# A change to a kernel

A Trainium2 kernel in raw Bass. Each change is traced through the code before it is run; then its result is given, and at the end why.

## The inputs

From the reference program:

~~~python
kernel_name = 'mk_metaformer_d1_conv_nhwc256_r2_303303'
~~~

The reference program's inputs, by name, type and shape:

~~~text
x: float32 [1, 64, 128, 128]
L0_conv_ln_w: float32 [64, 128, 128]
L0_conv_ln_b: float32 [64, 128, 128]
L0_conv_wq: float32 [128, 64]
L0_conv_wk: float32 [128, 64]
L0_conv_wv: float32 [128, 64]
L0_conv_wb: float32 [4, 64]
L0_conv_wg_w: float32 [128, 64]
L0_conv_wg_b: float32 [128]
L0_conv_wrep_w: float32 [64, 128]
L0_conv_wrep_b: float32 [64]
L0_ffn_Wg: float32 [128, 8]
L0_ffn_bg: float32 [8]
L0_ffn_W1: float32 [8, 128, 512]
L0_ffn_b1: float32 [8, 512]
L0_ffn_W2: float32 [8, 512, 128]
L0_ffn_b2: float32 [8, 128]
~~~

## The kernel

This version passes the check below. Parts that the changes do not touch are left out, as marked.

~~~python
from contextlib import ExitStack
import concourse.bass as bass
from concourse import mybir
P = 128
F32 = mybir.dt.float32
F32R = mybir.dt.float32r
F16 = mybir.dt.float16
I32 = mybir.dt.int32
ALU = mybir.AluOpType
ACT = mybir.ActivationFunctionType
AX_X = mybir.AxisListType.X
RSQRT_SEED = float(0x5F3759DF)
BIG = 3.0e38
class Chain:
    def __init__(self, engine, sem):
        self.engine, self.sem, self.count = engine, sem, 0
    def link(self, instruction):
        self.count += 1
        instruction.then_inc(self.sem, 1)
        self.engine.wait_ge(self.sem, self.count)
def wait(engine, sem, value):
    if isinstance(value, int) and value <= 0:
        return
    engine.wait_ge(sem, value)
# ... lines 25 to 32 left out
def build(nc, x, ln_w, ln_b, wq, wk, wv, wb, wg_w, wg_b, wrep_w, wrep_b, Wg, bg, W1, b1, W2, b2, out):
    _, C, H, W = x.shape
# ... lines 35 to 37 left out
    HALF = H // 2
    R = 4
    UNITS = H // R
    NQ = R * W
    ROWSTATS = 6
    CH = 4
    CR = HALF // CH
    E, _, HID = W1.shape
    HB = HID // P
    TOKENS = C * H
    TILE = 256
    TILES = 2 * TOKENS // TILE + E - 1
    SLOTS = TILES * TILE
    ROW = W + 4
# ... lines 52 to 54 left out
    with ExitStack() as ctx:
# ... lines 56 to 61 left out
        xt = sb("xt", [P, HALF, W])
# ... lines 63 to 65 left out
        ones = sb("ones", [P, P])
# ... lines 67 to 74 left out
        gstat = sb("gstat", [P, 8])
# ... lines 76 to 80 left out
        ebits = sb("ebits", [P, 4], I32)
        ebits2 = sb("ebits2", [P, 4], I32)
# ... lines 83 to 89 left out
        w_raw = [lnw_sb, lnb_sb]
        b1_sb = sb("b1_sb", [P, E, HB])
        b2_row = sb("b2_row", [1, E * P])
        wg_sb = sb("wg_sb", [P, E])
        bgate_row = sb("bgate_row", [1, E])
        wsq = sb("wsq", [P, 2])
        hscale = sb("hscale", [P, 4])
        inv_hscale = sb("inv_hscale", [P, 4])
        y_scale = sb("y_scale", [P, 1])
        order8 = sb("order8", [P, E])
        before = sb("before", [P, P])
# ... lines 101 to 111 left out
        b1_sq = sb("b1_sq", [P, E * HB])
        b1_sum = sb("b1_sum", [P, 1])
# ... lines 114 to 155 left out
        pay = sbm("pay", [P, HALF, ROW])
        w_h = [sbm(f"w{n}_h", [P, E, HB, P], F16) for n in (1, 2)]
        w_l = [sbm(f"w{n}_l", [P, E, HB, P], F16) for n in (1, 2)]
        b2_parts = sbm("b2_parts", [1, E, HB, P], F32R)
        ones_x = sbm("ones_x", [1, P], F32R)
# ... lines 161 to 170 left out
        weight = [sbm(f"weight{k}", [P, HALF]) for k in range(2)]
# ... lines 172 to 182 left out
        yin = w_raw
# ... lines 184 to 187 left out
        A = psum("A")
        B = psum("B")
# ... lines 190 to 226 left out
        res_done = sem("res_done")
# ... lines 228 to 239 left out
        ffn_in = sem("ffn_in")
        small_in = sem("small_in")
        wsq_ready = sem("wsq_ready")
        b1_summing = sem("b1_summing")
        b1_summed = sem("b1_summed")
        dve_step2 = sem("dve_step2")
        wsq_summed = sem("wsq_summed")
        hscale_ready = sem("hscale_ready")
        w_high = sem("w_high")
        w_split = sem("w_split")
# ... lines 250 to 279 left out
        y_added = sem("y_added")
# ... lines 281 to 287 left out
        def chunk(c):
            return slice(c * CR, (c + 1) * CR)
        block = ctx.enter_context(nc.Block())
        FIRST = 6
        LAST = UNITS + 3
        def attention_steps(step, engine):
            for s in range(FIRST):
                step(s, s % 2)
            with engine.Fori(FIRST // 2, UNITS // 2) as g:
                step(2 * g, 0)
                step(2 * g + 1, 1)
            for s in range(UNITS, LAST):
                step(s, s % 2)
        def unit(s, p, delay, operation, *args):
            u = s - delay
            if not isinstance(u, int) or 0 <= u < UNITS:
                operation(u, (p + delay) % 2, *args)
        def rows(u, p):
            if isinstance(u, int):
# ... lines 307 to 322 stand in the diff
        def tile_stages(s):
            if not isinstance(s, int):
                return True, True, True, True
            return s + 1 < TILES, 0 <= s < TILES, 1 <= s <= TILES, s >= 2
        def tile_at(t):
            return slice(t, t + 1) if isinstance(t, int) else bass.ds(t, 1)
        def expert_of(engine, table, t, step):
            return engine.value_load(table[0:1, tile_at(t)], min_val=0, max_val=(E - 1) * step)
        GROUPS = HALF // R
        def group_steps(engine, step):
            step(0, 0)
            step(1, 1)
            with engine.Fori(1, GROUPS // 2) as g:
# ... lines 336 to 345 stand in the diff
            chain.link(nc.vector.tensor_scalar(mean[:, k], mean[:, k], 0.5, None, ALU.mult))
            chain.link(nc.vector.tensor_tensor(tmp_a[:, k], me, mo, ALU.subtract))
            chain.link(nc.vector.scalar_tensor_tensor(tmp_a[:, k], tmp_a[:, k], 0.25, tmp_a[:, k], ALU.mult, ALU.mult))
            chain.link(nc.vector.tensor_tensor(tmp_b[:, k], ve, vo, ALU.add))
            chain.link(nc.vector.scalar_tensor_tensor(var[:, k], tmp_b[:, k], 1.0 / W, tmp_a[:, k], ALU.mult, ALU.add))
            chain.link(nc.vector.tensor_scalar(rstd2[:, k], var[:, k], eps, None, ALU.add))
            rsqrt(nc, chain, rstd[:, k], rstd2[:, k], tmp_a[:, k], tmp_b[:, k])
        def power_of_two(chain, scale, square, bits, bits2):
            chain.link(nc.vector.tensor_scalar(bits, square.bitcast(I32), 23, None, ALU.arith_shift_right))
            chain.link(nc.vector.tensor_scalar(bits2, bits, -125.0, None, ALU.add))
            chain.link(nc.vector.tensor_scalar(bits, bits2, 1, None, ALU.arith_shift_right))
            chain.link(nc.vector.tensor_scalar(bits2, bits, -1.0, 141.0, ALU.mult, ALU.add))
            chain.link(nc.vector.tensor_scalar(scale.bitcast(I32), bits2, 23, None, ALU.arith_shift_left))
        @block.sync
        def _(sp):
            for c in range(CH):
                for f in range(2):
                    sp.dma_start(xt[f * C:(f + 1) * C, chunk(c), :], xv[f, :, chunk(c), :]).then_inc(x_in[c], 16)
# ... lines 364 to 371 left out
            sp.wait_ge(bias_copied, HALF // R)
# ... lines 373 to 377 left out
            sp.dma_start(w_raw[0][:].rearrange("p a r w -> p (a r w)").rearrange("p (e h) -> p e h", e=E),
                         W1.rearrange("e d h -> d e h")).then_inc(ffn_in, 16)
            sp.dma_start(w_raw[1][:].rearrange("p a r w -> p (a r w)").rearrange("p (e b d) -> p e b d", e=E, b=HB),
                         W2.rearrange("e (b p) d -> p e b d", p=P)).then_inc(ffn_in, 16)
            for e in range(E):
                sp.dma_start(b1_sb[:, e, :], b1[e].rearrange("(b p) -> p b", p=P),
                             allow_slow_non_contiguous=True).then_inc(small_in, 16)
            sp.dma_start(b2_row[:], b2.rearrange("(o e) d -> o (e d)", o=1)).then_inc(small_in, 16)
            sp.dma_start(wg_sb[:], Wg).then_inc(small_in, 16)
            sp.dma_start(bgate_row[:], bg.rearrange("(o e) -> o e", o=1)).then_inc(small_in, 16)
# ... lines 388 to 402 left out
            for p in range(2):
                sp.wait_ge(y_sent[p], 32 * ((TILES + 1 - p) // 2))
            ev = expert_out[0:2 * TOKENS].rearrange("(s c f i) w -> s f c i w", s=2, f=2, i=HALF)
            for c in range(CH):
                wait(sp, y_added, c - 1)
                for f in range(2):
                    for k in range(2):
                        sp.dma_start(yin[c % 2][f * C:(f + 1) * C, k], ev[k, f, :, chunk(c), :]).then_inc(y_in[c % 2], 16)
            for c in range(CH):
                sp.wait_ge(y_added, c + 1)
                for f in range(2):
                    sp.dma_start(outv[f, :, chunk(c), :], xt[f * C:(f + 1) * C, chunk(c), :]).then_inc(stored, 16)
            sp.wait_ge(stored, 32 * CH)
        @block.gpsimd
        def _(pool):
# ... lines 418 to 442 left out
            nc.gpsimd.memset(blank[:, W + 1:W + 2], float(NOWHERE)).then_inc(const_ready, 1)
            def copy_x1(u, p):
                if p == 0:
                    wait(pool, xs_ready, u)
                    nc.gpsimd.tensor_copy(xf[:].rearrange("p (r w) -> p r w", w=W), x1[:, rows(u, 0), :]).then_inc(xf_ready, 1)
            def low_x(u, p):
# ... lines 449 to 452 left out
                nc.gpsimd.tensor_tensor(xs[p][lo], xf[hi], xs[p][hi], ALU.subtract).then_inc(xs_ready, 1)
            def gate(u, p, half):
                pool.wait_ge(norm_done, 2 * u + half + 1)
                if half == 0:
                    wait(pool, ogt_full, u - 1)
                    pool.wait_ge(xs_ready, min(u + 3, UNITS) if isinstance(u, int) else u + 3)
                k = slice(2 * half, 2 * half + 2)
                nc.gpsimd.tensor_tensor(og[p][:, k, :], gt[p][:, k, :], on[half][:], ALU.mult).then_inc(og_part, 1)
                pool.wait_ge(og_part, 2 * u + half + 1)
                nc.gpsimd.tensor_tensor(og[p][:, k, :], og[p][:, k, :], on[half][:], ALU.add).then_inc(og_ready, 1)
            def step(s, p):
                unit(s, p, 0, copy_x1)
                unit(s, p, 3, gate, 0)
                unit(s, p, 3, gate, 1)
                unit(s, p, 0, low_x)
# ... lines 468 to 470 left out
            for k in range(2):
                pool.wait_ge(meta_ready, k + 1)
                for i in range(HALF):
                    pool.indirect_dma_start(routed, bass.IndirectOffsetOnAxis(ap=pos[k][:, i:i + 1], axis=0),
                                            pay[:, i, :], None).then_inc(scattered[k], 16)
# ... lines 476 to 488 left out
        def _(act):
            for c in range(CH):
                if c >= 2:
                    act.wait_ge(lnw_used, c - 1)
                for f in range(2):
                    act.dma_start(lnw_sb[f * C:(f + 1) * C, c % 2], lwv[f, :, chunk(c), :]).then_inc(lnw_in[c % 2], 16)
                if c < 2:
                    for f in range(2):
                        act.dma_start(lnb_sb[f * C:(f + 1) * C, c % 2], lbv[f, :, chunk(c), :]).then_inc(lnb_in[c % 2], 16)
            chain = Chain(act, act_step)
            act.wait_ge(w_in, 12 * 16)
            nc.scalar.activation(wrep_ordered[:].rearrange("o (h c) -> o h c", h=NH),
                                 wrep_raw[:].rearrange("o (c h) -> o h c", h=NH), ACT.Copy).then_inc(wrep_reordered, 1)
            for n in range(3):
                chain.link(nc.scalar.activation(square_junk[:, 0:C], wraw[:, n, 0, :], ACT.Square,
                                                accum_out=sums[:, n:n + 1]))
            for c in range(CH):
                act.wait_ge(x1_ready, c + 1)
                if c + 2 < CH:
                    for f in range(2):
                        act.dma_start(lnb_sb[f * C:(f + 1) * C, c % 2], lbv[f, :, chunk(c + 2), :]).then_inc(lnb_in[c % 2], 16)
# ... lines 510 to 517 left out
                for n in range(c * (CR // R), (c + 1) * (CR // R)):
                    act.wait_ge(bias_done, n + 1)
                    nc.scalar.activation(bias_rows[:, n * NQ:(n + 1) * NQ], S[n % 4][0:2 * NH, :], ACT.Copy).then_inc(bias_copied, 1)
            def high_x(u, p):
# ... lines 522 to 524 left out
                nc.scalar.activation(xs[p][hi], xf[hi], ACT.Copy).then_inc(xs_high, 1)
            def high_qk(u, p, n):
# ... lines 527 to 529 left out
                nc.scalar.activation(qk[n][0][p][:], A[:], ACT.Copy).then_inc(qk_high, 1)
            def gate_and_high_v(u, p, half):
                act.wait_ge(vg_full, 2 * u + half + 1)
                wait(act, og_ready, 2 * (u - 2) + half + 1)
                av = A[:].rearrange("p (r s c) -> p r s c", r=2, s=2)
                nc.scalar.activation(gt[p][:, 2 * half:2 * half + 2, :], av[:, :, 1, :], ACT.Tanh, scale=0.5)
                nc.scalar.activation(vh[p][:, 2 * half:2 * half + 2, :, 0:D],
                                     av[:, :, 0, :].rearrange("p r (h d) -> p r h d", d=D), ACT.Copy).then_inc(vg_high, 1)
            def high_p(u, p, i):
                act.wait_ge(pt_full, 4 * u + i + 1)
                wait(act, pv_done, 4 * u + i - 1)
                nc.scalar.activation(ph[i % 2][:], PT[i % 2][:], ACT.Copy).then_inc(ph_ready, 1)
            def exponentials(u, p, h):
                act.wait_ge(logits_ready, 4 * u + h + 1)
                for i in range(R):
                    last = nc.scalar.activation(L[p][:, h, i, :], L[p][:, h, i, :], ACT.Exp, scale=-1.0,
                                                bias=lmin[p][:, h * R + i:h * R + i + 1])
                last.then_inc(exp_done, 1)
            def high_og(u, p):
                act.wait_ge(ogt_full, u + 1)
                wait(act, oproj_done, u)
                nc.scalar.activation(ogT_h[:], B[:], ACT.Copy).then_inc(ogt_high, 1)
            def step(s, p):
                unit(s, p, 2, exponentials, 3)
                unit(s, p, 1, gate_and_high_v, 0)
                unit(s, p, 2, high_p, 0)
                unit(s, p, 0, high_x)
                unit(s, p, 2, high_p, 1)
                unit(s, p, 1, gate_and_high_v, 1)
                unit(s, p, 3, high_og)
                unit(s, p, 1, exponentials, 0)
                unit(s, p, 0, high_qk, 0)
                unit(s, p, 1, exponentials, 1)
                unit(s, p, 0, high_qk, 1)
                unit(s, p, 2, high_p, 2)
# ... lines 565 to 584 stand in the diff
                nc.scalar.activation(stage[p][:], pay[:, bass.ds(g * R, R), 0:W], ACT.Copy).then_inc(staged, 1)
            def copy_transposed(g, p):
                act.wait_ge(stage_T, g + 1)
                wait(act, lg_full, g - 1)
                nc.scalar.activation(xnT[p][:], PT[p][:], ACT.Copy).then_inc(xnT_ready, 1)
            def step(s, p):
                if not isinstance(s, int) or s < GROUPS:
                    stage_rows(s, p)
                if not isinstance(s, int) or s >= 1:
                    copy_transposed(s - 1, 1 - p)
# ... lines 595 to 600 stand in the diff
                    t, p = s + 1, 1 - q
                    act.wait_ge(fxT_full, t + 1)
                    nc.scalar.activation(fx_h[p][:], AB[p][:, 0:TILE], ACT.Copy).then_inc(fx_high, 1)
                if first:
                    t, p = s, q
                    e = expert_of(act, b1_at, s, HB)
                    for pair in range(2):
                        act.wait_ge(h_full, 2 * t + pair + 1)
                        for k in range(2):
                            b = 2 * pair + k
                            last = nc.scalar.activation(hf[p][:, b, :], S[2 * p + pair][:, k * TILE:(k + 1) * TILE], ACT.Gelu,
                                                        scale=inv_hscale[:, 0:1], bias=b1_flat[:, bass.ds(e + b, 1)])
                        last.then_inc(gelu_done, 1)
                if weighting:
                    t, p = s - 2, q
                    wait(act, y_sent[p], (t // 2) * 32 if isinstance(t, int) else (t - p) * 16)
                    act.wait_ge(y_full, t + 1)
                    for k in range(2):
                        last = nc.scalar.activation(yo[p][:, k, :], PT[p][:, k * P:(k + 1) * P], ACT.Copy,
                                                    scale=meta[:, tile_at(t), k, 0:1])
                    last.then_inc(y_ready, 1)
            act.wait_ge(table_ready, 1)
            act.wait_ge(small_in, 16 * (E + 3))
            tile_steps(act, tile_step)
        @block.vector
        def _(dve):
# ... lines 627 to 633 stand in the diff
                                                   ALU.subtract, ALU.mult)
                chain.link(last)
                dve.wait_ge(lnw_in[c % 2], 32 * (c // 2 + 1))
                nc.vector.tensor_tensor(x1[:, k, :], x1[:, k, :], lnw_sb[:, c % 2], ALU.mult).then_inc(lnw_used, 1)
            chain.link(nc.vector.tensor_tensor(tmp_a[:], rstd[:], rstd[:], ALU.mult))
            chain.link(nc.vector.tensor_tensor(tmp_b[:], tmp_a[:], var[:], ALU.mult))
            nc.vector.tensor_reduce(gstat[:, 0:1], tmp_b[:], AX_X, ALU.add).then_inc(rowvar_ready, 1)
# ... lines 641 to 644 left out
            chain.link(nc.vector.tensor_tensor(bg_l[:], bg_f[:], bg_h[:], ALU.subtract))
            chain.link(nc.vector.tensor_copy(ones_r[:], ones[:]))
            dve.wait_ge(rowvar_summed, 1)
            chain.link(nc.vector.tensor_scalar(gstat[:, 1:2], B[:, 0:1], 1.0 / (P * HALF), 1e-5, ALU.mult, ALU.add))
            rsqrt(nc, chain, grstd[:], gstat[:, 1:2], gtmp[:, 0:1], gtmp2[:, 0:1])
            dve.wait_ge(lnw_used, CH)
            for c in range(CH):
                k = chunk(c)
                dve.wait_ge(lnb_in[c % 2], 32 * (c // 2 + 1))
                nc.vector.scalar_tensor_tensor(x1[:, k, :], x1[:, k, :], grstd[:, 0:1], lnb_sb[:, c % 2],
                                               ALU.mult, ALU.add).then_inc(x1_ready, 1)
            dve.wait_ge(squares_ready, 1)
            nc.vector.tensor_reduce(sums[:, 3:4], xsq[:], AX_X, ALU.add).then_inc(sums_ready, 1)
            dve.wait_ge(squares_summed, 1)
            chain.link(nc.vector.tensor_copy(gstat[:, 0:4], B[:, 0:4]))
            chain.link(nc.vector.tensor_scalar(gstat[:, 4:7], gstat[:, 0:3], gstat[:, 3:4], 1e-30, ALU.mult, ALU.max))
            power_of_two(chain, scales[:, 0:3], gstat[:, 4:7], ebits[:, 0:3], ebits2[:, 0:3])
            chain.link(nc.vector.reciprocal(inv_scales[:, 0:3], scales[:, 0:3]))
            chain.link(nc.vector.tensor_scalar(bias_scale[:], scales[:, 0:1], scales[:, 1:2], float(D) ** 0.5, ALU.mult, ALU.mult))
            chain.link(nc.vector.tensor_scalar(logit_scale[:], inv_scales[:, 0:1], inv_scales[:, 1:2], -float(D) ** -0.5, ALU.mult, ALU.mult))
            dve.wait_ge(w_transposed, 1)
            for n in range(3):
                last = nc.vector.tensor_scalar(w4[:, n, :], PT[0][:, n * P:(n + 1) * P], scales[:, n:n + 1], None, ALU.mult)
            chain.link(nc.vector.tensor_copy(w4[:, 3, :], PT[0][:, 3 * P:4 * P]))
            chain.link(nc.vector.tensor_copy(w4h[:], w4[:]))
            for f in range(2):
                k = slice(f * C, (f + 1) * C)
                last = nc.vector.tensor_tensor(w4l[k, f], w4[k], w4h[k], ALU.subtract)
# ... lines 673 to 681 left out
            chain.link(nc.vector.tensor_scalar(biasN[:], biasN[:], bias_scale[:, 0:1], None, ALU.mult))
            def low_qk(u, p, n):
                dve.wait_ge(qk_high, 2 * u + n + 1)
                nc.vector.tensor_tensor(qk[n][1][p][:], A[:], qk[n][0][p][:], ALU.subtract).then_inc(qk_low, 1)
            def low_v(u, p, half):
                dve.wait_ge(vg_high, 2 * u + half + 1)
                av = A[:].rearrange("p (r s c) -> p r s c", r=2, s=2)
                nc.vector.tensor_tensor(vl[p][:, 2 * half:2 * half + 2, :, 0:D],
                                        av[:, :, 0, :].rearrange("p r (h d) -> p r h d", d=D),
                                        vh[p][:, 2 * half:2 * half + 2, :, 0:D], ALU.subtract).then_inc(vg_low, 1)
            def low_p(u, p, i):
                dve.wait_ge(ph_ready, 4 * u + i + 1)
                nc.vector.tensor_tensor(pl[i % 2][:], PT[i % 2][:], ph[i % 2][:], ALU.subtract).then_inc(pl_ready, 1)
            def logits(u, p, h):
# ... lines 696 to 700 left out
                for i in range(R):
                    last = nc.vector.tensor_tensor_reduce(
                        out=L[p][:, h, i, :], in0=S[h][:, i * P:(i + 1) * P], in1=biasN[:, h, :],
                        scale=logit_scale[:, 0:1], scalar=BIG, op0=ALU.add, op1=ALU.min,
                        accum_out=lmin[p][:, h * R + i:h * R + i + 1])
                last.then_inc(logits_ready, 1)
            def normalise(u, p, half):
                dve.wait_ge(pv_done, 4 * u + 2 * half + 2)
                ov = B[:, 0:2 * NH * (D + 1)].rearrange("p (r h d) -> p r h d", r=2, h=NH)
                wait(dve, og_ready, 2 * u + half - 1)
                nc.vector.reciprocal(rden[half][:], ov[:, :, :, D]).then_inc(rden_ready, 1)
                dve.wait_ge(rden_ready, 2 * u + half + 1)
                nc.vector.tensor_tensor(on[half][:].rearrange("p r (h d) -> p r h d", d=D), ov[:, :, :, 0:D],
                                        rden[half][:].unsqueeze(3).broadcast_to([P, 2, NH, D]), ALU.mult).then_inc(norm_done, 1)
            def low_og(u, p):
                dve.wait_ge(ogt_high, u + 1)
                nc.vector.tensor_tensor(ogT_l[:], B[:], ogT_h[:], ALU.subtract).then_inc(ogt_low, 1)
            def residual(u, p):
                dve.wait_ge(oproj_done, u + 1)
                k = slice(p * C, (p + 1) * C)
# ... lines 721 to 728 stand in the diff
                unit(s, p, 1, logits, 2)
                unit(s, p, 0, low_qk, 0)
                unit(s, p, 3, residual)
                unit(s, p, 1, logits, 3)
                unit(s, p, 0, low_qk, 1)
                unit(s, p, 2, normalise, 0)
                unit(s, p, 2, low_p, 2)
                unit(s, p, 2, low_p, 3)
# ... lines 737 to 766 stand in the diff
                if i % R == R - 1:
# ... lines 768 to 778 stand in the diff
            spread = lambda v: v.unsqueeze(2).broadcast_to(rows_e)
            chain.link(nc.vector.tensor_tensor(lg[:], S[0][:].rearrange("p (i e) -> p i e", e=E), bgate_all[:].unsqueeze(1).broadcast_to(rows_e), ALU.add))
            for k in range(2):
                chain.link(nc.vector.tensor_reduce(top[k][:], lg[:], AX_X, ALU.max))
                chain.link(nc.vector.tensor_tensor(r_a[:], lg[:], spread(top[k][:]), ALU.is_equal))
                chain.link(nc.vector.tensor_tensor(r_b[:], r_a[:], order8[:].unsqueeze(1).broadcast_to(rows_e), ALU.mult))
                chain.link(nc.vector.tensor_reduce(key[:], r_b[:], AX_X, ALU.max))
                chain.link(nc.vector.tensor_tensor(oh[k][:], r_b[:], spread(key[:]), ALU.is_equal))
                if k == 0:
                    chain.link(nc.vector.scalar_tensor_tensor(lg[:], oh[0][:], -BIG, lg[:], ALU.mult, ALU.add))
            chain.link(nc.vector.tensor_tensor(picked[:], oh[0][:], oh[1][:], ALU.add))
            nc.vector.tensor_tensor(key[:], top[1][:], top[0][:], ALU.subtract).then_inc(gap_ready, 1)
# ... lines 791 to 793 left out
            while step_rows < HALF:
                nc.vector.tensor_copy(dst[:, 0:step_rows, :], src[:, 0:step_rows, :])
                chain.link(nc.vector.tensor_tensor(dst[:, step_rows:, :], src[:, step_rows:, :], src[:, 0:HALF - step_rows, :], ALU.add))
                src, dst = dst, src
                step_rows *= 2
            assert src is picked
            nc.vector.tensor_tensor(r_b[:], picked[:], r_a[:], ALU.subtract).then_inc(totals_ready, 1)
            dve.wait_ge(totals_ready, 1)
            dve.wait_ge(totals_summed, 2)
            chain.link(nc.vector.tensor_copy(counts[:], B[:, 0:2 * E]))
            tf, tg, th = tiles_f
            chain.link(nc.vector.tensor_scalar(tiles_i[:], counts[:, E:2 * E], float(TILE - 1), None, ALU.add))
# ... lines 806 to 808 left out
            for d in (1, 2, 4):
                nc.vector.tensor_copy(b[:, 0:d], a[:, 0:d])
                chain.link(nc.vector.tensor_tensor(b[:, d:], a[:, d:], a[:, 0:E - d], ALU.add))
                a, b = b, (th if a is tf else a)
            inclusive = a
            chain.link(nc.vector.tensor_tensor(first_row[:], inclusive[:], tf[:], ALU.subtract))
            chain.link(nc.vector.scalar_tensor_tensor(first_row2[:], first_row[:], float(TILE), counts[:, 0:E], ALU.mult, ALU.add))
            chain.link(nc.vector.memset(tile_expert[:], 0.0))
            for e in range(E - 1):
                chain.link(nc.vector.tensor_scalar(tile_cmp[:], tile_no[:], inclusive[0:1, e:e + 1], None, ALU.is_ge))
# ... lines 819 to 824 stand in the diff
                chain.link(nc.vector.tensor_reduce(posf[:], r_a[:], AX_X, ALU.add))
                chain.link(nc.vector.tensor_copy(pos[k][:], posf[:]))
            dve.wait_ge(gate_exp, 1)
            chain.link(nc.vector.tensor_scalar(key[:], gate_e[:], 1.0, None, ALU.add))
            chain.link(nc.vector.reciprocal(weight[0][:], key[:]))
# ... lines 830 to 837 stand in the diff
                tokens, first, second, weighting = tile_stages(s)
                if tokens:
                    t, p = s + 1, 1 - q
                    dve.wait_ge(fx_high, t + 1)
                    nc.vector.tensor_tensor(fx_l[p][:], AB[p][:, 0:TILE], fx_h[p][:], ALU.subtract).then_inc(fx_ready, 1)
                    nc.vector.tensor_copy(meta[:, tile_at(t), :, :], rows_in[p][:, :, W:W + 2].unsqueeze(1)).then_inc(meta_kept, 1)
                if weighting:
                    t, p = s - 2, q
                    wait(dve, y_sent[p], (t // 2) * 32 if isinstance(t, int) else (t - p) * 16)
                    dve.wait_ge(meta_kept, t + 1)
                    nc.vector.tensor_copy(yidx[p][:].unsqueeze(1), meta[:, tile_at(t), :, 1]).then_inc(yidx_ready, 1)
                if first:
                    t, p = s, q
                    for pair in range(2):
                        b = slice(2 * pair, 2 * pair + 2)
                        dve.wait_ge(gelu_done, 2 * t + pair + 1)
                        nc.vector.tensor_scalar(hh[p][:, b, :], hf[p][:, b, :], hscale[:, 2:3], None, ALU.mult).then_inc(hh_ready, 1)
                        dve.wait_ge(hh_ready, 2 * t + pair + 1)
                        nc.vector.scalar_tensor_tensor(hl[p][:, b, :], hf[p][:, b, :], hscale[:, 2:3], hh[p][:, b, :],
                                                       ALU.mult, ALU.subtract).then_inc(hl_ready, 1)
            dve.wait_ge(table_ready, 1)
            tile_steps(dve, tile_step)
# ... lines 860 to 867 stand in the diff
            pe.wait_ge(w_in, 12 * 16)
            for n in range(4):
                last = nc.tensor.transpose(PT[0][:, n * P:(n + 1) * P], wraw[:, n].rearrange("o f c -> o (f c)"), identity[:])
            last.then_inc(w_transposed, 1)
            pe.wait_ge(wrep_reordered, 1)
            nc.tensor.transpose(PT[1][:, 0:C], wrep_ordered[:], identity[0:C, 0:C]).then_inc(wrep_transposed, 1)
            pe.wait_ge(rowvar_ready, 1)
            nc.tensor.matmul(B[:, 0:1], ones[:], gstat[:, 0:1], start=True, stop=True).then_inc(rowvar_summed, 1)
            pe.wait_ge(wb_in, 32)
            for n in range(HALF // R):
                if n % (CR // R) == 0:
                    pe.wait_ge(x1_ready, n // (CR // R) + 1)
                wait(pe, bias_copied, n - 3)
                nc.tensor.matmul(S[n % 4][0:2 * NH, :], wb_sb[:], x1[:, n * R:(n + 1) * R, :].rearrange("p r w -> p (r w)"),
                                 start=True, stop=True).then_inc(bias_done, 1)
            pe.wait_ge(sums_ready, 1)
            nc.tensor.matmul(B[:, 0:4], ones[:], sums[:, 0:4], start=True, stop=True).then_inc(squares_summed, 1)
            pe.wait_ge(weights_ready, 1)
            def project_qk(u, p, n):
# ... lines 887 to 891 left out
                nc.tensor.matmul(A[:], w4h[:, n, :], xs[p][:], start=True, stop=False)
                nc.tensor.matmul(A[:], w4l[:, p, n, :], xs[p][:], start=False, stop=True).then_inc(qk_full, 1)
            def project_vg(u, p, half):
# ... lines 895 to 898 left out
                av = A[:].rearrange("p (r s c) -> p r s c", r=2, s=2)
                flags = dict(skip_group_check=True)
                for r in range(2):
                    i = 2 * half + r
                    xi = xs[p][:, i * P:(i + 1) * P]
                    nc.tensor.matmul(A[:, r * 256:(r + 1) * 256], xi, w4h[:, 2:4, :], start=r == 0, stop=False, **flags)
                    nc.tensor.matmul(A[:, r * 256:(r + 1) * 256], xi, w4l[:, p, 2:4, :], start=False, stop=False, **flags)
# ... lines 906 to 909 left out
            def scores(u, p, pair):
# ... lines 911 to 914 left out
                for i in range(R):
                    c = slice(i * P, (i + 1) * P)
                    for m, (a, b) in enumerate(((q_h, k_h), (q_h, k_l), (q_l, k_h))):
                        for h in (2 * pair, 2 * pair + 1):
                            d = slice(h * D, (h + 1) * D)
# ... lines 920 to 928 left out
            def values(u, p, i):
# ... lines 930 to 932 left out
                if i == 0:
                    wait(pe, res_done, u)
                if i == 2:
                    pe.wait_ge(norm_done, 2 * u + 1)
                for h in range(NH):
                    k = slice(h * P, (h + 1) * P)
                    o = ((i % 2) * NH + h) * (D + 1)
                    dst = B[:, o:o + D + 1]
# ... lines 941 to 944 left out
            def transpose_og(u, p):
                pe.wait_ge(og_ready, 2 * u + 2)
                for i in range(R):
                    last = nc.tensor.transpose(B[:, i * P:(i + 1) * P], og[p][:, i, :], identity[:])
                last.then_inc(ogt_full, 1)
            def project_out(u, p):
                pe.wait_ge(ogt_low, u + 1)
                nc.tensor.matmul(B[:], wrep_h[:], ogT_h[:], start=True, stop=False)
                nc.tensor.matmul(B[:], wrep_h[:], ogT_l[:], start=False, stop=False)
                nc.tensor.matmul(B[:], wrep_l[:], ogT_h[:], start=False, stop=True).then_inc(oproj_done, 1)
            def step(s, p):
# ... lines 956 to 963 stand in the diff
                unit(s, p, 2, values, 2)
                unit(s, p, 0, project_vg, 0)
                unit(s, p, 2, values, 3)
                unit(s, p, 1, transpose_p, 0)
                unit(s, p, 1, transpose_p, 1)
                unit(s, p, 0, project_vg, 1)
                unit(s, p, 2, transpose_og)
# ... lines 971 to 982 stand in the diff
                for i in range(R):
                    last = nc.tensor.transpose(PT[p][:, i * P:(i + 1) * P], stage[p][:, i, :], identity[:])
                last.then_inc(stage_T, 1)
            def gate_logits(g, p):
                pe.wait_ge(xnT_ready, g + 1)
                for i in range(R):
                    last = nc.tensor.matmul(S[0][:, bass.ds(g * (R * E) + i * E, E)], xnT[p][:, i * P:(i + 1) * P], wg_sb[:],
                                            start=True, stop=True)
                last.then_inc(lg_full, 1)
            def step(s, p):
                if not isinstance(s, int) or s < GROUPS:
                    transpose_rows(s, p)
                if not isinstance(s, int) or s >= 1:
                    gate_logits(s - 1, 1 - p)
            group_steps(pe, step)
# ... lines 998 to 1003 stand in the diff
                tokens, first, second, weighting = tile_stages(s)
                e_first = None
                if tokens:
                    t, p = s + 1, 1 - q
                    pe.wait_ge(rows_loaded[p], 16 * (t // 2 + 1) if isinstance(t, int) else (t - p) * 8 + 16)
                    for k in range(2):
                        last = nc.tensor.transpose(AB[p][:, k * P:(k + 1) * P], rows_in[p][:, k, 0:W], identity[:])
                    last.then_inc(fxT_full, 1)
                if first:
# ... lines 1013 to 1023 left out
                if second:
                    t, p = s - 1, 1 - q
                    if e_second is None:
                        e_second = expert_of(pe, w_at, s - 1, HID)
                    wait(pe, y_ready, t - 1)
                    for k in range(2):
                        nc.tensor.matmul(PT[p][:, 0:2 * P].rearrange("p (k d) -> p k d", k=2), ones_x[:],
# ... lines 1031 to 1033 left out
                    for b in range(HB):
                        block_at = bass.ds(e_second + b * P, P)
                        for h_part, w_part in ((hh, w2_h), (hl, w2_h), (hh, w2_l)):
                            for k in range(2):
                                last = nc.tensor.matmul(PT[p][:, k * P:(k + 1) * P], h_part[p][:, b, k * P:(k + 1) * P],
                                                        w_part[:, block_at], start=False,
                                                        stop=b == HB - 1 and w_part is w2_l, skip_group_check=True)
# ... lines 1041 to 1043 left out
            pe.wait_ge(w_split, 2)
# ... lines 1045 to 1062 left out
~~~

## The check

Each version is built for the chip and then run in the instruction-level simulator with its race detector on. The run must end, and the outputs must be finite and agree with the reference within bounds. A version can fail by a data race, a semaphore race, a deadlock, NaN or inf, wrong values, a read of memory that it has not written, or a refusal by the build. The simulator fills memory that was never written with NaN and refuses most reads of bytes that still belong to an earlier tile.

## Change 1, to the kernel above

~~~diff
--- before.py
+++ after.py
@@ -307,16 +307,17 @@
                 return slice((u // 2) * R, (u // 2) * R + R)
             g0 = (u - p) * (R // 2)
             return bass.ds(g0, R)
+        BODY = 8
         def tile_steps(engine, step):
-            assert TILES % 4 == 3
+            assert (TILES - 7) % BODY == 0
             step(-1, 1)
             e = step(0, 0)
             for s in range(1, 6):
                 e = step(s, s % 2, e)
-            with engine.Fori(0, (TILES - 7) // 4) as g:
-                e = step(4 * g + 6, 0)
-                for k in range(1, 4):
-                    e = step(4 * g + 6 + k, k % 2, e)
+            with engine.Fori(0, (TILES - 7) // BODY) as g:
+                e = step(BODY * g + 6, 0)
+                for k in range(1, BODY):
+                    e = step(BODY * g + 6 + k, k % 2, e)
             e = step(TILES - 1, 0)
             step(TILES, 1, e)
             step(TILES + 1, 0)
@@ -336,10 +337,11 @@
                 step(2 * g, 0)
                 step(2 * g + 1, 1)
             step(GROUPS, 0)
-        def row_statistics(dve, chain, k, eps):
-            for i in range(k.start, k.stop):
+        def row_statistics(first, stop):
+            for i in range(first, stop):
                 last = nc.vector.bn_stats(rowstat[:, i, :], xt[:, i, :])
-            chain.link(last)
+            return last
+        def row_scales(chain, k, eps):
             me, ve = rowstat[:, k, 1], rowstat[:, k, 2]
             mo, vo = rowstat[:, k, 4], rowstat[:, k, 5]
             chain.link(nc.vector.tensor_tensor(mean[:, k], me, mo, ALU.add))
@@ -565,20 +567,6 @@
                 unit(s, p, 2, high_p, 3)
                 unit(s, p, 1, exponentials, 2)
             attention_steps(step, act)
-            act.wait_ge(ffn_in, 32)
-            act.wait_ge(res_done, UNITS)
-            for n in range(2):
-                raw = w_raw[n][:].rearrange("p a r w -> p (a r w)")
-                last = nc.scalar.activation(w_h[n][:].rearrange("p e b d -> p (e b d)"), raw, ACT.Square,
-                                            accum_out=wsq[:, n:n + 1])
-                if n == 0:
-                    chain.link(last)
-                else:
-                    last.then_inc(wsq_ready, 1)
-            act.wait_ge(hscale_ready, 1)
-            for n in range(2):
-                nc.scalar.activation(w_h[n][:].rearrange("p e b d -> p (e b d)"), w_raw[n][:].rearrange("p a r w -> p (a r w)"),
-                                     ACT.Copy, scale=hscale[:, n:n + 1]).then_inc(w_high, 1)
             def stage_rows(g, p):
                 act.wait_ge(xn_ready, g + 1)
                 wait(act, stage_T, g - 1)
@@ -595,6 +583,20 @@
             group_steps(act, step)
             act.wait_ge(gap_ready, 1)
             nc.scalar.activation(gate_e[:], key[:], ACT.Exp).then_inc(gate_exp, 1)
+            act.wait_ge(ffn_in, 32)
+            act.wait_ge(res_done, UNITS)
+            for n in range(2):
+                raw = w_raw[n][:].rearrange("p a r w -> p (a r w)")
+                last = nc.scalar.activation(w_h[n][:].rearrange("p e b d -> p (e b d)"), raw, ACT.Square,
+                                            accum_out=wsq[:, n:n + 1])
+                if n == 0:
+                    chain.link(last)
+                else:
+                    last.then_inc(wsq_ready, 1)
+            act.wait_ge(hscale_ready, 1)
+            for n in range(2):
+                nc.scalar.activation(w_h[n][:].rearrange("p e b d -> p (e b d)"), w_raw[n][:].rearrange("p a r w -> p (a r w)"),
+                                     ACT.Copy, scale=hscale[:, n:n + 1]).then_inc(w_high, 1)
             def tile_step(s, q, _=None):
                 tokens, first, second, weighting = tile_stages(s)
                 if tokens:
@@ -627,7 +629,8 @@
             chain = Chain(dve, dve_step)
             for c in range(CH):
                 dve.wait_ge(x_in[c], 32)
-                row_statistics(dve, chain, chunk(c), 1e-6)
+                chain.link(row_statistics(c * CR, (c + 1) * CR))
+                row_scales(chain, chunk(c), 1e-6)
                 k = chunk(c)
                 for i in range(c * CR, (c + 1) * CR):
                     last = nc.vector.tensor_scalar(x1[:, i, :], xt[:, i, :], mean[:, i:i + 1], rstd[:, i:i + 1],
@@ -721,8 +724,8 @@
                 dst = xt[k, rows(u, p), :].rearrange("p r w -> p (r w)")
                 nc.vector.scalar_tensor_tensor(dst, B[k, :], brep[k, 0:1], dst, ALU.add, ALU.add).then_inc(res_done, 1)
             def step(s, p):
+                unit(s, p, 1, logits, 1)
                 unit(s, p, 2, low_p, 0)
-                unit(s, p, 1, logits, 1)
                 unit(s, p, 2, low_p, 1)
                 unit(s, p, 1, low_v, 1)
                 unit(s, p, 3, low_og)
@@ -737,30 +740,20 @@
                 unit(s, p, 0, logits, 0)
                 unit(s, p, 2, normalise, 1)
                 unit(s, p, 0, low_v, 0)
-            attention_steps(step, dve)
+            def step_and_statistics(s, p):
+                step(s, p)
+                if isinstance(s, int) and UNITS <= s <= UNITS + 1:
+                    complete = (s - 3 + 1) // 2 * R
+                    dve.wait_ge(res_done, s - 2)
+                    row_statistics(24 * (s - UNITS), min(24 * (s - UNITS + 1), complete))
+            attention_steps(step_and_statistics, dve)
+            row_statistics(48, HALF - R)
             dve.wait_ge(res_done, UNITS)
             chain.count = 0
             chain.sem = dve_step2
             chain.link(nc.vector.memset(pay[:, :, W + 2:ROW], 0.0))
-            row_statistics(dve, chain, slice(0, HALF), 1e-5)
-            dve.wait_ge(wsq_summed, 1)
-            chain.link(nc.vector.tensor_copy(gstat[:, 0:2], A[:, 0:2]))
-            chain.link(nc.vector.tensor_scalar(gstat[:, 3:4], gstat[:, 0:1], float(4 * W), 1e-12, ALU.mult, ALU.add))
-            chain.link(nc.vector.tensor_scalar(gstat[:, 4:6], gstat[:, 0:2], 1e-12, None, ALU.max))
-            dve.wait_ge(small_in, 16 * (E + 3))
-            chain.link(nc.vector.tensor_tensor(b1_sq[:], b1_sb[:].rearrange("p e b -> p (e b)"), b1_sb[:].rearrange("p e b -> p (e b)"), ALU.mult))
-            nc.vector.tensor_reduce(b1_sum[:], b1_sq[:], AX_X, ALU.add).then_inc(b1_summing, 1)
-            dve.wait_ge(b1_summed, 1)
-            chain.link(nc.vector.scalar_tensor_tensor(gstat[:, 6:7], B[:, 0:1], 4.0, gstat[:, 3:4], ALU.mult, ALU.add))
-            power_of_two(chain, hscale[:, 0:3], gstat[:, 4:7], ebits[:, 0:3], ebits2[:, 0:3])
-            chain.link(nc.vector.reciprocal(inv_hscale[:, 0:3], hscale[:, 0:3]))
-            nc.vector.tensor_scalar(y_scale[:], inv_hscale[:, 1:2], inv_hscale[:, 2:3], None, ALU.mult).then_inc(hscale_ready, 1)
-            dve.wait_ge(hscale_ready, 1)
-            chain.link(nc.vector.tensor_scalar(b2_row[:], b2_row[:], hscale[0:1, 1:2], hscale[0:1, 2:3], ALU.mult, ALU.mult))
-            b2_e = b2_row[:].rearrange("o (e d) -> o e d", e=E)
-            chain.link(nc.vector.tensor_copy(b2_parts[:, :, 0, :], b2_e))
-            chain.link(nc.vector.tensor_tensor(b2_parts[:, :, 1, :], b2_e, b2_parts[:, :, 0, :], ALU.subtract))
-            chain.link(nc.vector.tensor_copy(ones_x[:], ones[0:1, :]))
+            chain.link(row_statistics(HALF - R, HALF))
+            row_scales(chain, slice(0, HALF), 1e-5)
             for i in range(HALF):
                 last = nc.vector.tensor_scalar(pay[:, i, 0:W], xt[:, i, :], mean[:, i:i + 1], rstd[:, i:i + 1],
                                                ALU.subtract, ALU.mult)
@@ -768,11 +761,6 @@
                     last.then_inc(xn_ready, 1)
             dve.wait_ge(bgate_spread, 1)
             chain.link(nc.vector.tensor_copy(bgate_all[:], B[:, E:2 * E]))
-            for n in range(2):
-                dve.wait_ge(w_high, n + 1)
-                nc.vector.scalar_tensor_tensor(w_l[n][:].rearrange("p e b d -> p (e b d)"),
-                                               w_raw[n][:].rearrange("p a r w -> p (a r w)"), hscale[:, n:n + 1],
-                                               w_h[n][:].rearrange("p e b d -> p (e b d)"), ALU.mult, ALU.subtract).then_inc(w_split, 1)
             dve.wait_ge(lg_full, GROUPS)
             dve.wait_ge(const_ready, 1)
             rows_e = [P, HALF, E]
@@ -819,6 +807,30 @@
                 chain.link(nc.vector.tensor_tensor(tile_expert[:], tile_expert[:], tile_cmp[:], ALU.add))
             chain.link(nc.vector.tensor_scalar(w_at[:], tile_expert[:], float(HID), None, ALU.mult))
             nc.vector.tensor_scalar(b1_at[:], tile_expert[:], float(HB), None, ALU.mult).then_inc(table_ready, 1)
+            def prepare_weights():
+                dve.wait_ge(wsq_summed, 1)
+                chain.link(nc.vector.tensor_copy(gstat[:, 0:2], A[:, 0:2]))
+                chain.link(nc.vector.tensor_scalar(gstat[:, 3:4], gstat[:, 0:1], float(4 * W), 1e-12, ALU.mult, ALU.add))
+                chain.link(nc.vector.tensor_scalar(gstat[:, 4:6], gstat[:, 0:2], 1e-12, None, ALU.max))
+                dve.wait_ge(small_in, 16 * (E + 3))
+                chain.link(nc.vector.tensor_tensor(b1_sq[:], b1_sb[:].rearrange("p e b -> p (e b)"), b1_sb[:].rearrange("p e b -> p (e b)"), ALU.mult))
+                nc.vector.tensor_reduce(b1_sum[:], b1_sq[:], AX_X, ALU.add).then_inc(b1_summing, 1)
+                dve.wait_ge(b1_summed, 1)
+                chain.link(nc.vector.scalar_tensor_tensor(gstat[:, 6:7], B[:, 0:1], 4.0, gstat[:, 3:4], ALU.mult, ALU.add))
+                power_of_two(chain, hscale[:, 0:3], gstat[:, 4:7], ebits[:, 0:3], ebits2[:, 0:3])
+                chain.link(nc.vector.reciprocal(inv_hscale[:, 0:3], hscale[:, 0:3]))
+                nc.vector.tensor_scalar(y_scale[:], inv_hscale[:, 1:2], inv_hscale[:, 2:3], None, ALU.mult).then_inc(hscale_ready, 1)
+                dve.wait_ge(hscale_ready, 1)
+                chain.link(nc.vector.tensor_scalar(b2_row[:], b2_row[:], hscale[0:1, 1:2], hscale[0:1, 2:3], ALU.mult, ALU.mult))
+                b2_e = b2_row[:].rearrange("o (e d) -> o e d", e=E)
+                chain.link(nc.vector.tensor_copy(b2_parts[:, :, 0, :], b2_e))
+                chain.link(nc.vector.tensor_tensor(b2_parts[:, :, 1, :], b2_e, b2_parts[:, :, 0, :], ALU.subtract))
+                chain.link(nc.vector.tensor_copy(ones_x[:], ones[0:1, :]))
+                for n in range(2):
+                    dve.wait_ge(w_high, n + 1)
+                    nc.vector.scalar_tensor_tensor(w_l[n][:].rearrange("p e b d -> p (e b d)"),
+                                                   w_raw[n][:].rearrange("p a r w -> p (a r w)"), hscale[:, n:n + 1],
+                                                   w_h[n][:].rearrange("p e b d -> p (e b d)"), ALU.mult, ALU.subtract).then_inc(w_split, 1)
             chain.link(nc.vector.tensor_tensor(r_b[:], r_b[:], first_row2[:].unsqueeze(1).broadcast_to(rows_e), ALU.add))
             for k in range(2):
                 chain.link(nc.vector.tensor_tensor(r_a[:], r_b[:], oh[k][:], ALU.mult))
@@ -830,8 +842,9 @@
             chain.link(nc.vector.tensor_tensor(weight[1][:], gate_e[:], weight[0][:], ALU.mult))
             for k in range(2):
                 if k:
+                    prepare_weights()
                     dve.wait_ge(scattered[0], 16 * HALF)
-                chain.link(nc.vector.tensor_scalar(pay[:, :, W], weight[k][:], y_scale[:, 0:1], None, ALU.mult))
+                chain.link(nc.vector.tensor_copy(pay[:, :, W], weight[k][:]))
                 nc.vector.tensor_scalar(pay[:, :, W + 1], token_id[:], float(k * TOKENS), None,
                                         ALU.add).then_inc(meta_ready, 1)
             def tile_step(s, q, _=None):
@@ -860,8 +873,11 @@
             for c in range(CH):
                 dve.wait_ge(y_in[c % 2], 64 * (c // 2 + 1))
                 for k in range(2):
-                    chain.link(nc.vector.tensor_tensor(xt[:, chunk(c), :], xt[:, chunk(c), :], yin[c % 2][:, k], ALU.add)) if k == 0 else \
-                        nc.vector.tensor_tensor(xt[:, chunk(c), :], xt[:, chunk(c), :], yin[c % 2][:, k], ALU.add).then_inc(y_added, 1)
+                    last = nc.vector.scalar_tensor_tensor(xt[:, chunk(c), :], yin[c % 2][:, k], y_scale[:, 0:1], xt[:, chunk(c), :],
+                                                          ALU.mult, ALU.add)
+                    if k == 0:
+                        chain.link(last)
+                last.then_inc(y_added, 1)
         @block.tensor
         def _(pe):
             pe.wait_ge(const_ready, 1)
@@ -956,8 +972,8 @@
                 unit(s, p, 0, project_qk, 0)
                 unit(s, p, 2, transpose_p, 2)
                 unit(s, p, 3, project_out)
+                unit(s, p, 0, project_qk, 1)
                 unit(s, p, 2, transpose_p, 3)
-                unit(s, p, 0, project_qk, 1)
                 unit(s, p, 2, values, 0)
                 unit(s, p, 2, values, 1)
                 unit(s, p, 0, scores, 0)
@@ -971,12 +987,8 @@
                 unit(s, p, 0, scores, 1)
             attention_steps(step, pe)
             pe.wait_ge(res_done, UNITS)
-            pe.wait_ge(wsq_ready, 1)
-            nc.tensor.matmul(A[:, 0:2], ones[:], wsq[:], start=True, stop=True).then_inc(wsq_summed, 1)
             pe.wait_ge(small_in, 16 * (E + 3))
             nc.tensor.matmul(B[:, E:2 * E], ones[0:1, :], bgate_row[:], start=True, stop=True).then_inc(bgate_spread, 1)
-            pe.wait_ge(b1_summing, 1)
-            nc.tensor.matmul(B[:, 0:1], ones[:], b1_sum[:], start=True, stop=True).then_inc(b1_summed, 1)
             def transpose_rows(g, p):
                 pe.wait_ge(staged, g + 1)
                 wait(pe, xnT_ready, g - 1)
@@ -998,6 +1010,10 @@
             pe.wait_ge(totals_ready, 1)
             nc.tensor.matmul(B[:, 0:E], before[:], picked[:, HALF - 1, :], start=True, stop=True).then_inc(totals_summed, 1)
             nc.tensor.matmul(B[:, E:2 * E], ones[:], picked[:, HALF - 1, :], start=True, stop=True).then_inc(totals_summed, 1)
+            pe.wait_ge(wsq_ready, 1)
+            nc.tensor.matmul(A[:, 0:2], ones[:], wsq[:], start=True, stop=True).then_inc(wsq_summed, 1)
+            pe.wait_ge(b1_summing, 1)
+            nc.tensor.matmul(B[:, 0:1], ones[:], b1_sum[:], start=True, stop=True).then_inc(b1_summed, 1)
             b2_flat = b2_parts[:].rearrange("o e b d -> o (e b d)")
             w1_h, w1_l, w2_h, w2_l = (w[:].rearrange("p e b d -> p (e b d)") for w in (w_h[0], w_l[0], w_h[1], w_l[1]))
             def tile_step(s, q, e_second=None):
~~~

### Trace

1. The hunks in order.
   - `tile_steps`: body of 4 becomes `BODY = 8`.
   - `row_statistics` is split into statistics (`rowstat`, `xt`) and `row_scales`.
   - Activation: the weight squares and `w_high` copies move behind `group_steps` and `gate_exp`.
   - Vector, first phase: the split is called.
   - Vector step: `logits(…,1)` and `low_p(…,0)` swap.
   - Vector: statistics are taken in the last attention steps; the hscale/b2 block and the `w_l` split become `prepare_weights`, called at `k == 1`.
   - `pay[:, :, W]` loses the `y_scale` factor; the final add gains it.
   - Tensor: `project_qk(…,1)` and `transpose_p(…,3)` swap; the `wsq` matmul (A) and `b1_sum` matmul (B) move behind the totals matmuls.

2. Sizes. `NQ = R*W` fills `A`, and a row is transposed as P columns, so W = 128 and P = 2C gives C = 64. The literals 24 and 48 fit HALF = 64 and UNITS = 32. `TOKENS` is 8192. `order8` and the doubling `(1, 2, 4)` give E = 8, so TILES = 64 + 7 = 71. `(71-7) % 8 == 0` holds, with 8 trips. Trip 0 covers s = 6..13, trip 3 covers 30..37, trip 7 covers 62..69, then 70, 71 and 72 follow. Parity: `BODY*g + 6` is even, so `k % 2` is still the parity. The runtime formula `(t - p) * 8 + 16` at t = 7, p = 1 gives 64, and `16*(7//2+1)` is 64. The carried `e` still comes from the previous step. Each body holds twice the `value_load` calls. The already unrolled static steps make eight (s = 0..5, 70, and more) without a limit, so only the register values derived from `g` are an unproved demand.

3. Do the early statistics read rows still awaiting a residual? Residual of unit u writes rows `(u//2)*4` onward in half u%2. At s = 32, `residual(29)` has been issued, `dve.wait_ge(res_done, 30)` waits for it, `complete` = 30//2*4 = 60, and rows 0..23 are read. At s = 33, the wait is 31, `complete` = 31//2*4 = 60, and rows 24..47 are read. Step 34 issues residual 31, which writes rows 60..63. `row_statistics(48, 60)` reads rows of units 24..29, all inside the met count of 31. Rows 60..63 follow `wait_ge(res_done, UNITS)`. All 64 rows are covered once. In the loop, s is not an int and the branch is off.

4. Is `rowstat` complete before `row_scales`? Only the last `bn_stats` is linked. The Trainium skill states that the VectorE queue is strict FIFO, and the memory writes of the earlier statistics precede the linked one, with a linked memset between as well. The earlier readers of `rowstat` were linked in the first phase. Its declaration is left out; it held live data before and after attention, and sharing with an attention buffer cannot be seen in the printed lines.

5. Vector swap. `logits(s-1, 1)` needs `scores(s-1, 0)`, issued in tensor step s-1 before `transpose_p` for unit s-2, which `low_p(s-2, 0)` needs. So the new first instruction waits for something earlier. Does it overwrite `L[p]` of unit s-3 too soon? `low_p(s-3, 3)` ran in vector step s-1 and waited on `ph_ready`, which follows `pt_full` of the last transpose of that unit. That read is finished. `lmin` of s-3 was used by exponentials before that transpose. `low_p` itself has its own wait on `ph_ready`, and `pl` reuse is covered through `high_p`'s `pv_done` wait of 4u+i-1.

6. Tensor swap. `project_qk(s, 1)` needs A released by `low_qk(s, 0)`. Ahead of that on Vector are `low_p` 0 and 1, `low_v(s-1,1)`, `low_og`, and `logits` 1 and 2. None needs `transpose_p(s-2, 3)`. On Activation, `high_qk(s,0)` follows `high_p` 0 and 1, `high_og` and exponentials 0; `high_p` 2 and 3 come after `high_qk(s,1)`. `project_out` is still ahead of both, feeding `residual`. No cycle forms. The bodies' waits are partly left out, but qk writes A and the transpose writes PT, and each keeps its order against its own predecessors. At s = 32..34 the qk part vanishes and the old order remains.

7. Moved matmul into A. Attention readers of A ended before `res_done` 32. The next writer is the tile transposes in `AB`; `pe.wait_ge(w_split, 2)` stands before them, and `w_split` comes after Vector's copy `A[:, 0:2]`. B: the totals go to B, and Vector copies `counts` from it. The `b1_sum` matmul waits for `b1_summing`, incremented in `prepare_weights`, after the linked copy. `bgate_all` was read from B before `totals_ready`. No bank is touched by two engines at once.

8. Deadlock over the new order. Tensor: group logits, totals, then `wsq_ready`. Activation: group copies, `gap_ready`, exp, squares, then `hscale_ready`. Vector: `lg_full`, `gap_ready`, `totals_ready`, `totals_summed`, `gate_exp`, first `meta_ready`, then `wsq_summed`, `b1_summed`, `hscale_ready`, `w_high`, `w_split`. Tensor reaches `wsq_summed` without anything later from Vector than totals, and Activation gets `hscale_ready` before Vector waits for `w_high`. The chain goes forward. Of `meta_ready`, the scatter of k = 0 needs only 1.

9. Lifetimes. `w_h`, `w_l`, `b2_parts` and `ones_x` are now written later and remain until the tiles, so their live spans only shrink. The removed vector waits `small_in` and `hscale_ready` moved with their readers. `w_raw` is read longer, until `w_split`; the sync queue's loads into `yin` wait for all `y_sent`, hence for tiles after `w_split`. `gstat` and `ebits` have no printed use between. `inv_hscale` is read by Gelu after Activation's own `hscale_ready`; b2 and `ones_x` precede `w_split` increments on the same queue.

10. Numbers. PT holds y times both scales; `yo` multiplies it by the plain weight. The final line computes `(yin * y_scale) + xt`, twice, so scale and sum are restored. `y_scale` comes from powers of two, so moving it costs no rounding. The scaled values stay in fp32, as the uncast load into fp32 `yin` shows. k = 0 is linked before k = 1 reads `xt`; k = 1 carries `y_added`, which the store waits on. The operands are SBUF with one `[P,1]` scalar, legal for Vector.

11. `pay[:, :, W]` at k = 0 reads a linked `weight[0]`; at k = 1 it is rewritten after `scattered[0]` reaches 16*64. `prepare_weights` does not touch `pay`.

12. Weighing. The riskiest new access is the statistics read of `xt` in step 33 and of rows 48..59 after it, closed by `dve.wait_ge(res_done, s - 2)` at 31 with residuals 30 and 31 limited to rows 60..63. The residual doubts are register pressure of the longer body and left-out waits and placement. The forecast is that the version passes.

Verdict before the run: it passes the check (chance of passing: 88 in 100).

### Result

The version passed the check.

## Why change 1 passed

A near version deadlocked:

~~~text
DeadlockException: Deadlock detected!
simulate(): machine quiescent with 18 timeline(s) still parked — deadlock:
  Core 0: DVE waits for PE, PE waits for DVE.
  The program has branches, so an instruction said to be still to come may never run.
  Core 0: DVE is stuck at I-3239 (TensorCopy, kernel.py:811): wsq_summed (Sem160) is 0 and must be >= 1. PE I-5049 (Matmult, kernel.py:1015) would add 1, but comes 1 instruction after I-5047, where PE is stuck.
  Core 0: PE is stuck at I-5047 (Matmult, kernel.py:1013): b1_summing (Sem157) is 0 and must be >= 1. DVE I-3248 (TensorReduce, kernel.py:816) would add 1, but comes 5 instructions after I-3239, where DVE is stuck.
[cut]
~~~

From that version to this one (the hunks that bear on the fault; 4 others are left out):

~~~diff
--- before.py
+++ after.py
@@ -1010,8 +1011,8 @@
             nc.tensor.matmul(B[:, 0:E], before[:], picked[:, HALF - 1, :], start=True, stop=True).then_inc(totals_summed, 1)
             nc.tensor.matmul(B[:, E:2 * E], ones[:], picked[:, HALF - 1, :], start=True, stop=True).then_inc(totals_summed, 1)
+            pe.wait_ge(wsq_ready, 1)
+            nc.tensor.matmul(A[:, 0:2], ones[:], wsq[:], start=True, stop=True).then_inc(wsq_summed, 1)
             pe.wait_ge(b1_summing, 1)
             nc.tensor.matmul(B[:, 0:1], ones[:], b1_sum[:], start=True, stop=True).then_inc(b1_summed, 1)
-            pe.wait_ge(wsq_ready, 1)
-            nc.tensor.matmul(A[:, 0:2], ones[:], wsq[:], start=True, stop=True).then_inc(wsq_summed, 1)
             b2_flat = b2_parts[:].rearrange("o e b d -> o (e b d)")
             w1_h, w1_l, w2_h, w2_l = (w[:].rearrange("p e b d -> p (e b d)") for w in (w_h[0], w_l[0], w_h[1], w_l[1]))
~~~

The easiest break lay in the two matmuls moved behind the totals. In `prepare_weights` Vector waits on `wsq_summed`, copies `A[:, 0:2]`, and only later produces `b1_sum` with the `b1_summing` increment. Tensor must therefore serve `wsq_summed` first. This version does: `pe.wait_ge(wsq_ready, 1)` and its matmul stand ahead of `pe.wait_ge(b1_summing, 1)`. `wsq_ready` comes from Activation, whose squares follow `gate_exp` and need nothing from `prepare_weights`. Vector can then go on to `b1_summing`, `b1_summed` and `hscale_ready`.

The near version had the two Tensor pairs the other way round. Its message shows PE at I-5047 with `b1_summing` at 0, one instruction before I-5049, which adds to `wsq_summed`. DVE is at I-3239 with `wsq_summed` at 0, five instructions before I-3248, which adds to `b1_summing`. That is a closed cycle in the program order of two queues, named by the message and visible in the code.

The early statistics hold too. At s = 32 the count waited for is 30 and rows 0..23 are read; at s = 33 it is 31 and rows 24..47 are read. Rows 60..63 come after `dve.wait_ge(res_done, UNITS)`.

On a chip. No chip run of this version is shown, and a pass in the simulator leaves that open.

The trace in hindsight. The forecast was right. Step 8 decided it: "Tensor reaches `wsq_summed` without anything later from Vector than totals" is exactly what the near version lacks.

Step 2 is false in "Each body holds twice the `value_load` calls". Activation goes from 4 to 8. Vector's printed `tile_step` has none. Tensor has one extra per trip through `if e_second is None`, so 5 to 9 if its left-out `first` block loads once. The same step's "make eight" for the static steps fits at most Tensor, under the same condition: Activation's static steps load seven times (s = 0..5 and 70), and Vector's none.

Steps 4, 5, 6 and 7 rest in part on left-out lines: the placement of `rowstat`, the opening waits of `logits` and `project_qk`, and what `AB` is. The pass settles the register doubt of step 2 for the build, and the left-out waits and placement for the simulator only.

To carry over. When a block of waits and increments moves on one engine and its partner matmuls move on another, list both queues in order and check that the partner serves the semaphores in the order in which the block waits on them.
